# A change to a kernel

A Trainium2 kernel in raw Bass for eight cores. Each change is traced through the code before it is run; then its result is given, and at the end why.

## The inputs

From the reference program:

~~~python
kernel_name = 'mk_recurrent_d1_jaxref_2048_e7dc9e'
def setup_inputs(seed: int = 0):
    np.random.seed(seed)
    _w = jnp.asarray
    def _L0_attn_setup():
        import jax, jax.numpy as jnp
        import numpy as np
        import math
        DIM = 2048
        NUM_HEADS = 32
        HEAD_DIM = DIM // NUM_HEADS
        SEQ_LEN = 2048
        BATCH = 2
        ROPE_BASE = 10000.0
        def apply_rope(inputs, positions):
            head_dim = inputs.shape[-1]
            fraction = 2.0 * jnp.arange(head_dim // 2, dtype=inputs.dtype) / head_dim
            timescale = ROPE_BASE ** fraction
            sinusoid = positions[:, None] / timescale[None, None, :]
            sinusoid = sinusoid[..., None]
            sin = jnp.sin(sinusoid)
            cos = jnp.cos(sinusoid)
            first, second = jnp.split(inputs, 2, axis=-1)
            return jnp.concatenate([first * cos - second * sin, second * cos + first * sin], axis=-1)
        key = jax.random.key(seed)
        ks = jax.random.split(key, 9)
        s = 0.02
        inp = {'x': jax.random.normal(ks[0], (BATCH, SEQ_LEN, DIM), dtype=jnp.float32), 'wq_w': jax.random.normal(ks[1], (DIM, DIM), dtype=jnp.float32) * s, 'wq_b': jnp.zeros((DIM,), dtype=jnp.float32), 'wk_w': jax.random.normal(ks[2], (DIM, DIM), dtype=jnp.float32) * s, 'wk_b': jnp.zeros((DIM,), dtype=jnp.float32), 'wv_w': jax.random.normal(ks[3], (DIM, DIM), dtype=jnp.float32) * s, 'wv_b': jnp.zeros((DIM,), dtype=jnp.float32), 'wo_w': jax.random.normal(ks[4], (DIM, DIM), dtype=jnp.float32) * s, 'wo_b': jnp.zeros((DIM,), dtype=jnp.float32)}
        return inp
    _L0_attn_in = _L0_attn_setup()
    def _L0_ffn_setup():
        import jax, jax.numpy as jnp
        import numpy as np
        EPS = 1e-08
        def _quantize(w):
            gamma = jnp.mean(jnp.abs(w))
            return jnp.clip(jnp.round(w / (gamma + EPS)), -1.0, 1.0)
        def _bitlinear(x, w):
            return jnp.matmul(x, _quantize(w).T)
        key = jax.random.key(seed)
        k1, k2, k3, k4 = jax.random.split(key, 4)
        d, h = (2048, 5632)
        x = jax.random.normal(k1, (4, 2048, d), dtype=jnp.float32)
        w1 = jax.random.normal(k2, (h, d), dtype=jnp.float32)
        w2 = jax.random.normal(k3, (h, d), dtype=jnp.float32)
        w3 = jax.random.normal(k4, (d, h), dtype=jnp.float32)
        return {'x': x, 'w1': w1, 'w2': w2, 'w3': w3}
    _L0_ffn_in = _L0_ffn_setup()
    _d = {
        "L0_attn_x": _L0_attn_in["x"],
        "L0_attn_wq_w": _L0_attn_in["wq_w"],
        "L0_attn_wq_b": _L0_attn_in["wq_b"],
        "L0_attn_wk_w": _L0_attn_in["wk_w"],
        "L0_attn_wk_b": _L0_attn_in["wk_b"],
        "L0_attn_wv_w": _L0_attn_in["wv_w"],
        "L0_attn_wv_b": _L0_attn_in["wv_b"],
        "L0_attn_wo_w": _L0_attn_in["wo_w"],
        "L0_attn_wo_b": _L0_attn_in["wo_b"],
        "L0_ffn_w1": _L0_ffn_in["w1"],
        "L0_ffn_w2": _L0_ffn_in["w2"],
        "L0_ffn_w3": _L0_ffn_in["w3"],
    }
    _x0 = _d["L0_attn_x"]
    _d["L0_attn_x"] = jax.random.normal(jax.random.fold_in(jax.random.key(seed), 1), (8, 2048, 2048), dtype=_x0.dtype)
    del _x0
    return _d
~~~

## The kernel

This version passes the check below. Parts that the changes do not touch are left out, as marked.

~~~python
import contextlib
import numpy as np
import ml_dtypes
import concourse.bass as bass
import concourse.mybir as mybir
from concourse.bass_utils import run_bass_kernel_spmd
F32 = mybir.dt.float32
BF16 = mybir.dt.bfloat16
AF = mybir.ActivationFunctionType
ALU = mybir.AluOpType
AX = mybir.AxisListType
ESZ = {F32: 4, BF16: 2}
class Cfg:
    def __init__(self, L=2048, NH=32, H=5632):
        self.L = L
        self.NH = NH
        self.HD = 64
        self.D = NH * self.HD
        self.H = H
        self.LT = L // 128
        self.DT = self.D // 128
        self.HT = H // 128
        self.OC = self.D // 512
        self.QB = L // 512
class Region:
# ... lines 26 to 29 left out
        self.cur = 0
    def take(self, name, sh, dt):
        nb = (sh[1] * ESZ[dt] + 63) & ~63
        assert self.cur + nb <= self.size, f"{name}: region overflow {self.cur + nb} > {self.size}"
        t = self.nc.alloc_sbuf_tensor_at(name, sh, dt, offset=self.base + self.cur)
        self.cur += nb
        return t
    def reset(self):
        self.cur = 0
def build_nc(cfg: Cfg):
    L, D, H, NH = cfg.L, cfg.D, cfg.H, cfg.NH
    LT, DT, HT, OC, QB = cfg.LT, cfg.DT, cfg.HT, cfg.OC, cfg.QB
    nc = bass.Bass("TRN2", target_bir_lowering=False, detect_race_conditions=False)
    es = contextlib.ExitStack()
    x_in = nc.dram_tensor("x", [L, D], F32, kind="ExternalInput")
    w_in = {m: nc.dram_tensor(m, [D, D], F32, kind="ExternalInput") for m in ("wq", "wk", "wv", "wo")}
# ... lines 46 to 52 stand in the diff
    id_c = nc.dram_tensor("id_c", [128, 128], BF16, kind="ExternalInput")
    out_t = nc.dram_tensor("out", [L, D], F32, kind="ExternalOutput")
    wbf = {m: nc.dram_tensor(f"{m}_bf", [D, D], BF16, kind="Internal") for m in ("wq", "wk", "wv", "wo")}
    xnT_sc = nc.dram_tensor("xnT_sc", [D, L], BF16, kind="Internal")
# ... lines 57 to 81 stand in the diff
    RC = Region(nc, C_OFF, C_SZ)
    id_sb = SB("id_sb", [128, 128], BF16)
    ones_r = SB("ones_r", [1, 128], BF16)
    ones_rf = SB("ones_rf", [1, 128], F32)
# ... lines 86 to 93 stand in the diff
    th_t = SB("th_t", [1, 4], F32)
    thv = SB("thv", [128, 3], F32)
    nthv = SB("nthv", [128, 3], F32)
# ... lines 97 to 116 left out
    RB.cur = max(RB.cur, p1_end)
# ... lines 118 to 121 left out
    sqf = RB.take("sqf", [128, 512], BF16)
    rtmp2 = RB.take("rtmp2", [128, 512], BF16)
    wXT = [RC.take("wXT0", [128, DT * 512], BF16), RC.take("wXT1", [128, DT * 512], BF16)]
# ... lines 125 to 173 stand in the diff
        pstr = [PA("pstr0", [128, 1024], BF16), PA("pstr1", [128, 1024], BF16)]
# ... lines 175 to 187 left out
        ps5 = [PC("ps50", [128, 512]), PC("ps51", [128, 512])]
# ... lines 189 to 200 stand in the diff
    d_wxt = [SEM("d_wxt0"), SEM("d_wxt1")]
    d_bias = [SEM("d_bias0"), SEM("d_bias1")]
# ... lines 203 to 227 stand in the diff
    a_sd = SEM("a_ln_sqrt")
    p_tr = SEM("p_transposed")
    v_gr = SEM("v_gamma_reduced")
    v_th = SEM("v_threshold")
# ... lines 232 to 234 left out
    v_ro = SEM("v_rope")
# ... lines 236 to 245 stand in the diff
    p_sc = SEM("p_scores")
    a_ex = SEM("a_exp")
    v_mk = SEM("v_masked")
    p_cm = SEM("p_context")
    v_nv = SEM("v_normalised")
    p_bc = SEM("p_broadcast")
# ... lines 252 to 261 stand in the diff
    MAT = ("q", "k", "v")
# ... lines 263 to 272 stand in the diff
    for (n, qb, kt0) in TASKS:
        MK.append(MK[-1] + (2 if kt0 >= 4 * qb else 0))
# ... lines 275 to 277 left out
    for gi in range(2):
# ... lines 279 to 307 stand in the diff
        e.dma_start(out=sin_sb[:, :], in_=sin_c.ap()).then_inc(d_sin, 16)
        for gi in range(3 * OC):
            m, oc, wb = "w" + MAT[gi // OC], gi % OC, gi % 2
# ... lines 311 to 313 left out
            for dt in range(DT):
                e.dma_start(out=wXT[wb][:, dt * 512:(dt + 1) * 512],
                            in_=wbf[m].ap()[oc * 512:(oc + 1) * 512, dt * 128:(dt + 1) * 128],
                            transpose=True).then_inc(d_wxt[wb], 16)
# ... lines 318 to 327 left out
        for b in range(2):
            e.wait_ge(d_qkst[b], 16 * OC * LT)
# ... lines 330 to 336 left out
        for gi in range(NT + 2):
            if gi < NT and gi % 40 == 0 and gi // 40 + 1 < NH // 2:
                pm = gi // 40
# ... lines 340 to 363 stand in the diff
                e.wait_ge(p_o, LT * (oc - 1))
            for dt in range(DT):
                e.dma_start(out=woT[oc % 2][:, dt * 512:(dt + 1) * 512],
# ... lines 367 to 413 stand in the diff
                src, cw = gamma_src(j)
# ... lines 415 to 427 stand in the diff
                u = gi * LT + lt
# ... lines 429 to 446 left out
                    e.activation(sqf[:, :], qr[u % 2][:, :], AF.Square).then_inc(a_n2, 1)
# ... lines 448 to 456 stand in the diff
        e.wait_ge(v_nm, 9)
        for gi in range(NT + 2):
            if gi < NT:
                n, qb, kt0 = TASKS[gi]
                e.wait_ge(p_sc, gi + 1)
                if gi >= 3:
# ... lines 463 to 498 stand in the diff
                u = gi * LT + lt
                if gi == 0:
# ... lines 501 to 503 left out
                    for half in range(2):
                        if lt >= 1:
                            e.wait_ge(v_ln, LNS * (lt - 1) + 10 + half)
                        for j in range(8):
                            dt = half * 8 + j
                            ins = e.transpose(pstr[half][:, j * 128:(j + 1) * 128],
# ... lines 510 to 546 left out
        for gi in range(NT + 2):
            if gi < NT:
# ... lines 549 to 555 left out
                for j in range(2):
                    kt = kt0 + j
                    ins = e.matmul(psS[gi % 3][:, j * 512:(j + 1) * 512],
# ... lines 559 to 561 left out
            if gi >= 2:
# ... lines 563 to 572 left out
                for j in range(2):
                    kt = kt0 + j
                    vsl = bass.AP(VBUF, kt * (NH * 65) + n * 65, [[LT * NH * 65, 128], [1, 65]])
                    ins = e.matmul(psc[:, :], vsl, expb[g % 3][:, j * 512:(j + 1) * 512],
# ... lines 577 to 582 left out
        e.wait_ge(a_ex, NT)
        for oc in range(OC):
            for lt in range(LT):
# ... lines 586 to 589 left out
                if u >= 2:
                    e.wait_ge(v_o, u - 1)
                for dt in range(DT):
                    e.matmul(ps5[u % 2][:, :], CTX[:, dt * L + lt * 128:dt * L + lt * 128 + 128],
# ... lines 594 to 636 stand in the diff
                cw = gamma_src(j)[1]
# ... lines 638 to 655 stand in the diff
        e.memset(ones64[64:65, :], 1.0).then_inc(v_ms, 1)
# ... lines 657 to 659 left out
        for gi in range(3 * OC):
            oc = gi % OC
            for lt in range(LT):
# ... lines 663 to 728 left out
                else:
# ... lines 730 to 733 left out
                    vdst = bass.AP(VBUF, lt * (NH * 65) + oc * 8 * 65, [[LT * NH * 65, 128], [65, 8], [1, 64]])
                    e.wait_ge(p_mm, u + 1)
                    e.tensor_copy(vdst, pqkv[u % 3][:, :]).then_inc(v_vv, 1)
# ... lines 737 to 745 stand in the diff
                    if m >= 1:
                        e.wait_ge(v_th, 4 * m)
                    e.tensor_reduce(gacc[:, NGJ + m:NGJ + m + 1], gacc[:, GB[m]:GB[m + 1]],
                                    AX.X, ALU.add).then_inc(v_th, 1)
                    e.wait_ge(p_th, 2 * m + 1)
                    e.tensor_scalar(th_t[0:1, m:m + 1], pg[:, :], 0.5 / ne, 0.5e-8,
                                    ALU.mult, ALU.add).then_inc(v_th, 1)
                    e.wait_ge(p_th, 2 * m + 2)
                    e.tensor_copy(thv[:, m:m + 1], pb2[:, :]).then_inc(v_th, 1)
                    e.wait_ge(v_th, 4 * m + 3)
                    e.tensor_scalar_mul(nthv[:, m:m + 1], thv[:, m:m + 1], -1.0).then_inc(v_th, 1)
        for lt in range(LT):
# ... lines 758 to 776 left out
        for gi in range(NT + 2):
# ... lines 778 to 785 left out
            if gi >= 2:
                g = gi - 2
                n, qb, kt0 = TASKS[g]
                if kt0 + 2 == 4 * qb + 4:
                    q = n * QB + qb
                    e.wait_ge(p_cm, g + 1)
                    if q >= 1:
                        e.wait_ge(p_bc, q)
                    e.reciprocal(rcs[64:65, :], psc[64:65, :]).then_inc(v_nv, 1)
                    e.wait_ge(p_bc, q + 1)
                    if q >= 1:
                        e.wait_ge(v_nv, 3 * q)
                    e.tensor_copy(bcs[:, :], psbc[:, :]).then_inc(v_nv, 1)
                    e.wait_ge(v_nv, 3 * q + 2)
# ... lines 800 to 818 stand in the diff
                e.wait_ge(p_cm, NT)
# ... lines 820 to 871 stand in the diff
            oc = gi % OC
            if gi >= 2:
                e.wait_ge(p_mm, LT * (gi - 1))
            e.dma_start(out=bias_sl[gi % 2][0:1, :],
                        in_=b_in["b" + MAT[gi // OC]].ap()[0:1, oc * 512:(oc + 1) * 512]).then_inc(d_bias[gi % 2], 16)
            for lt in range(LT):
                u = gi * LT + lt
                if gi == 0:
                    e.wait_ge(v_ln, LNS * (lt + 1))
                    e.dma_start(out=bass.AP(xnT_sc, lt * 128, [[L, 128], [128 * L, DT], [1, 128]]),
                                in_=bass.AP(XNT, lt * 128, [[DT * L, 128], [L, DT], [1, 128]])).then_inc(d_xnt, 16)
                if gi < 2 * OC:
# ... lines 884 to 897 left out
                    e.tensor_tensor(tC, qeB, co, ALU.mult).then_inc(g_ro, 1)
                    e.tensor_tensor(tD, qeA, si, ALU.mult).then_inc(g_ro, 1)
# ... lines 900 to 903 left out
                    e.tensor_tensor(qrB, tC, tD, ALU.add).then_inc(g_ro, 1)
                    e.wait_ge(v_ro, 5 * u + 3)
                    e.wait_ge(g_ro, 3 * u + 3)
# ... lines 907 to 966 stand in the diff
        def _(e):
            sp_program(e)
        @block.scalar
        def _(e):
            act_program(e)
        @block.tensor
        def _(e):
            pe_program(e)
        @block.vector
        def _(e):
            dve_program(e)
        @block.gpsimd
        def _(e):
            pool_program(e)
    return nc
def make_consts(cfg: Cfg):
    L, NH, LT = cfg.L, cfg.NH, cfg.LT
# ... lines 984 to 991 left out
    sin_c = np.ascontiguousarray(
        sin.reshape(LT, 128, NH).transpose(1, 0, 2).reshape(128, LT * NH)
    ).astype(ml_dtypes.bfloat16)
# ... lines 995 to 1000 stand in the diff
    common = {
        "wq": np.ascontiguousarray(wq_, np.float32),
        "wk": np.ascontiguousarray(wk_, np.float32),
        "wv": np.ascontiguousarray(wv_, np.float32),
        "wo": np.ascontiguousarray(wo_, np.float32),
        "bq": np.ascontiguousarray(bq_, np.float32).reshape(1, -1),
# ... lines 1007 to 1015 stand in the diff
# ... lines 1016 to 1021 left out
def kernel(L0_attn_x, L0_attn_wq_w, L0_attn_wq_b, L0_attn_wk_w, L0_attn_wk_b,
           L0_attn_wv_w, L0_attn_wv_b, L0_attn_wo_w, L0_attn_wo_b,
           L0_ffn_w1, L0_ffn_w2, L0_ffn_w3):
    cfg = Cfg()
# ... lines 1026 to 1032 left out
~~~

## The check

Each version is built for the chip and then run in the instruction-level simulator with its race detector on. The run must end, and the outputs must be finite and agree with the reference within bounds. A version can fail by a data race, a semaphore race, a deadlock, NaN or inf, wrong values, a read of memory that it has not written, or a refusal by the build. The simulator fills memory that was never written with NaN and refuses most reads of bytes that still belong to an earlier tile. The race detector takes semaphore waits and drains, with what follows from them, as order. Queue order serves between TensorE's matmuls and transposes, except in the row-tile case below; on another engine it does not order a compute instruction's write after an earlier compute instruction's read, whatever the distance. It also counts as data races, when nothing orders them, two engines on one PSUM bank and 32-partition quadrant, reads included; two matmuls from different row tiles of one tiling mode into one bank and quadrant; and two Pool instructions in which different Q7 cores both read or both write the same 16 partitions, the cores being counted from each operand's start partition. A wait on an engine's compute instruction covers its earlier compute instructions. Most reads of SBUF or PSUM bytes last written under another tensor's name are refused, padding included.

## Change 1, to the kernel above

~~~diff
--- before.py
+++ after.py
@@ -46,7 +46,7 @@
     b_in = {m: nc.dram_tensor(m, [1, D], F32, kind="ExternalInput") for m in ("bq", "bk", "bv", "bo")}
     w1 = nc.dram_tensor("w1", [H, D], F32, kind="ExternalInput")
     w2 = nc.dram_tensor("w2", [H, D], F32, kind="ExternalInput")
-    w3 = nc.dram_tensor("w3", [D, H], F32, kind="ExternalInput")
+    w3 = nc.dram_tensor("w3", [H, D], F32, kind="ExternalInput")
     cos_c = nc.dram_tensor("cos_c", [128, LT * NH], BF16, kind="ExternalInput")
     sin_c = nc.dram_tensor("sin_c", [128, LT * NH], BF16, kind="ExternalInput")
     ut_c = nc.dram_tensor("ut_c", [128, 896], BF16, kind="ExternalInput")
@@ -57,25 +57,17 @@
     q_sc = nc.dram_tensor("q_sc", [L, D], BF16, kind="Internal")
     k_sc = nc.dram_tensor("k_sc", [L, D], BF16, kind="Internal")
     s_sc = nc.dram_tensor("s_sc", [L, D], BF16, kind="Internal")
-    w1q = nc.dram_tensor("w1q", [H, D], BF16, kind="Internal")
-    w2q = nc.dram_tensor("w2q", [H, D], BF16, kind="Internal")
-    w3q = nc.dram_tensor("w3q", [D, H], BF16, kind="Internal")
-    w1qT = nc.dram_tensor("w1qT", [H // 256, D * 256], BF16, kind="Internal")
-    w2qT = nc.dram_tensor("w2qT", [H // 256, D * 256], BF16, kind="Internal")
-    w3qT = nc.dram_tensor("w3qT", [D // 512, H * 512], BF16, kind="Internal")
+    hid_sc = nc.dram_tensor("hid_sc", [LT * 128, HT * 128], BF16, kind="Internal")
     def SB(n, sh, dt):
         return es.enter_context(nc.sbuf_tensor(n, sh, dt))
     def SEM(n):
         return es.enter_context(nc.semaphore(n))
-    TOP = nc.sbuf_top
+    C_SZ = 2 * DT * 1024 + 2 * (LT * NH * 2) + 2048
     A_SZ = DT * L * 2
-    B_SZ = max(HT * 1024 * 2, ((LT * NH * 65 * 2 + 63) & ~63) + 22528, 16 * D + 8 * H)
-    P4RC = H * 2 + 1024 + 1024 + 1792 + 6 * L * 2
-    C_SZ = max(max(2 * DT * 1024 + 2 * (LT * NH * 2) + 2048, P4RC) + 8192 + 4096 + 512,
-               3 * DT * 512 + 2048, 2 * HT * 512 + 8192)
-    A_OFF = TOP - A_SZ
-    B_OFF = A_OFF - B_SZ
-    C_OFF = B_OFF - C_SZ
+    B_SZ = A_SZ + 3 * 8192 + 4 * 4096
+    C_OFF = (nc.sbuf_top - C_SZ - A_SZ - B_SZ) // 64 * 64
+    A_OFF = C_OFF + C_SZ
+    B_OFF = A_OFF + A_SZ
     nc.sbuf_top = C_OFF
     RA = Region(nc, A_OFF, A_SZ)
     RB = Region(nc, B_OFF, B_SZ)
@@ -86,8 +78,7 @@
     ones_cf = SB("ones_cf", [128, 1], F32)
     GW = 1024
     NG1 = HT * (D // GW)
-    W3G = (H + GW - 1) // GW
-    NG3 = DT * W3G
+    NG3 = HT * (D // GW)
     NGJ = 2 * NG1 + NG3
     GB = [0, NG1, 2 * NG1, NGJ]
     gacc = SB("gacc", [128, NGJ + 4], F32)
@@ -125,49 +116,40 @@
     cos_sb = RC.take("cos_sb", [128, LT * NH], BF16)
     sin_sb = RC.take("sin_sb", [128, LT * NH], BF16)
     bias_sl = [RC.take("bias_sl0", [1, 512], BF16), RC.take("bias_sl1", [1, 512], BF16)]
-    RC.cur = max(RC.cur, P4RC)
-    dch = [RC.take("dch0", [128, 1024], F32), RC.take("dch1", [128, 1024], F32)]
-    q2a = RC.take("q2a", [128, 1024], BF16)
-    q2c = RC.take("q2c", [128, 1024], BF16)
     RA.reset()
     CTX = RA.take("CTX", [128, DT * L], BF16)
     RB.cur = vb_save
     expb = [RB.take(f"expb{i}", [128, 1024], BF16) for i in range(3)]
     RC.reset()
-    H2 = H // 2
-    rpb = [RC.take(f"rpb_{i}", [128, H2], BF16) for i in range(2)]
     rcs = RC.take("rcs", [128, 512], BF16)
     bcs = RC.take("bcs", [64, 512], BF16)
     ut_sb = RC.take("ut_sb", [128, 896], BF16)
     qtb = [RC.take(f"qtb{i}", [128, L], BF16) for i in range(3)]
     ktb = [RC.take(f"ktb{i}", [128, L], BF16) for i in range(3)]
-    W3W = H // 4
-    w3ch_rel = RB.cur
-    w3ch = RB.take("w3ch", [128, W3W], F32)
-    w3qa = RB.take("w3qa", [128, W3W], BF16)
-    w3qc = RB.take("w3qc", [128, W3W], BF16)
-    D2 = D // 2
-    rpb3 = [RB.take(f"rpb3_{i}", [128, D2], BF16) for i in range(2)]
-    RB.cur = 0
-    woT = [RB.take("woT0", [128, DT * 512], BF16), RB.take("woT1", [128, DT * 512], BF16)]
-    stile = [RB.take("st0", [128, 512], BF16), RB.take("st1", [128, 512], BF16)]
-    bias5 = [RB.take("bias5_0", [1, 512], BF16), RB.take("bias5_1", [1, 512], BF16)]
-    RA.reset()
-    RB.cur = 0
     RC.reset()
-    XNT2 = RA.take("XNT2", [128, DT * L], BF16)
-    HIDT = RB.take("HIDT", [128, HT * 1024], BF16)
-    w12b = [RC.take(f"w12b{i}", [128, DT * 256], BF16) for i in range(3)]
-    sgb = RC.take("sgb", [128, 256], BF16)
-    x2b = RC.take("x2b", [128, 256], BF16)
-    RC.cur = 0
-    w3b = [RC.take(f"w3b_{i}", [128, HT * 256], BF16) for i in range(2)]
-    RC.cur = max(RC.cur, 3 * ((DT * 512 + 63) & ~63) + 2 * 512)
-    gb6 = RC.take("gb6", [128, 256], BF16)
-    sob = [RC.take("sob0", [128, 256], BF16), RC.take("sob1", [128, 256], BF16)]
-    xob = [RC.take("xob0", [128, 256], F32), RC.take("xob1", [128, 256], F32)]
-    oub = [RC.take("oub0", [128, 256], F32), RC.take("oub1", [128, 256], F32)]
-    sgf6 = RC.take("sgf6", [128, 256], F32)
+    woT = [RC.take("woT0", [128, DT * 512], BF16), RC.take("woT1", [128, DT * 512], BF16)]
+    stile = [RC.take("st0", [128, 512], BF16), RC.take("st1", [128, 512], BF16)]
+    bias5 = [RC.take("bias5_0", [1, 512], BF16), RC.take("bias5_1", [1, 512], BF16)]
+    HH = HT // 2
+    w3a = [nc.alloc_sbuf_tensor_at(f"w3a{i}", [128, 1024], BF16,
+                                   offset=(A_OFF + i * 2048 if i < 32 else C_OFF + (i - 32) * 2048)) for i in range(HT)]
+    RC.cur = 12 * 2048
+    w3s = [RC.take(f"w3s{i}", [128, 512], F32) for i in range(2)]
+    hidb = [RC.take(f"hidb{i}", [128, 512], BF16) for i in range(4)]
+    sgb = [RC.take(f"sgb{i}", [128, 512], F32) for i in range(2)]
+    RB.reset()
+    XNT2 = RB.take("XNT2", [128, DT * L], BF16)
+    stg = [RB.take(f"stg{i}", [128, DT * 128], F32) for i in range(3)]
+    wb = [RB.take(f"wb{i}", [128, DT * 128], BF16) for i in range(4)]
+    RB.reset()
+    w3b = [RB.take(f"w3b{i}", [128, 1024], BF16) for i in range(32)]
+    hch = [RB.take(f"hch{i}", [128, HH * 128], BF16) for i in range(3)]
+    xob = RB.take("xob", [128, 1024], F32)
+    sob = RB.take("sob", [128, 1024], BF16)
+    RB.cur = A_SZ + 3 * 8192
+    w3b += [RB.take(f"w3b{i}", [128, 1024], BF16) for i in range(32, 40)]
+    RC.cur = 12 * 2048 + 2 * 2048
+    w3b += [RC.take(f"w3b{i}", [128, 1024], BF16) for i in range(40, HT)]
     with contextlib.ExitStack() as ps_a:
         def PA(n, sh, dt=F32):
             return ps_a.enter_context(nc.psum_tensor(n, sh, dt))
@@ -189,12 +171,12 @@
     with contextlib.ExitStack() as ps_d:
         def PD(n, sh):
             return ps_d.enter_context(nc.psum_tensor(n, sh, F32))
-        p61 = [PD(f"p61_{i}", [128, 512]) for i in range(2)]
-        p62 = [PD(f"p62_{i}", [128, 512]) for i in range(2)]
+        px1 = [PD(f"px1_{i}", [128, 512]) for i in range(4)]
+        px2 = [PD(f"px2_{i}", [128, 512]) for i in range(4)]
     with contextlib.ExitStack() as ps_e:
         def PE_(n, sh):
             return ps_e.enter_context(nc.psum_tensor(n, sh, F32))
-        p63 = [PE_(f"p63_{i}", [128, 2048]) for i in range(2)]
+        po = [PE_(f"po_{i}", [128, 1024]) for i in range(4)]
     d_id, d_cos, d_sin, d_ut = SEM("d_id"), SEM("d_cos"), SEM("d_sin"), SEM("d_ut")
     d_cast = {m: SEM("d_cast_" + m) for m in ("wq", "wk", "wv", "wo")}
     d_x = [SEM("d_x0"), SEM("d_x1")]
@@ -203,25 +185,19 @@
     d_gch = [SEM("d_gch0"), SEM("d_gch1")]
     d_xnt = SEM("d_xnt_st")
     d_qkst = [SEM("d_qkst0"), SEM("d_qkst1")]
-    d_dch = [SEM("d_dch0"), SEM("d_dch1")]
-    d_wqst = SEM("d_wqst")
-    d_rpb = [SEM("d_rpb0"), SEM("d_rpb1")]
-    d_rpst = [SEM("d_rpst0"), SEM("d_rpst1")]
-    d_w3ch = SEM("d_w3ch")
-    d_w3st = SEM("d_w3st")
-    d_rp3 = [SEM("d_rp30"), SEM("d_rp31")]
-    d_rp3st = [SEM("d_rp3st0"), SEM("d_rp3st1")]
     d_qt = [SEM(f"d_qt{i}") for i in range(3)]
     d_kt = [SEM(f"d_kt{i}") for i in range(3)]
     d_wo = [SEM("d_wo0"), SEM("d_wo1")]
     d_b5 = [SEM("d_b50"), SEM("d_b51")]
     d_sst = [SEM("d_sst0"), SEM("d_sst1")]
     d_xnt2 = SEM("d_xnt2")
-    d_w12 = [SEM(f"d_w12{i}") for i in range(3)]
-    d_w3b = [SEM("d_w3b0"), SEM("d_w3b1")]
-    d_xob = [SEM("d_xob0"), SEM("d_xob1")]
-    d_sob = [SEM("d_sob0"), SEM("d_sob1")]
-    d_out = [SEM("d_out0"), SEM("d_out1")]
+    d_stg = [SEM(f"d_stg{i}") for i in range(3)]
+    d_w3s = [SEM("d_w3s0"), SEM("d_w3s1")]
+    d_hst = [SEM(f"d_hid_st{i}") for i in range(4)]
+    d_hch = [SEM(f"d_hch{i}") for i in range(3)]
+    d_xob = SEM("d_xob")
+    d_sob = SEM("d_sob")
+    d_out = SEM("d_out")
     v_ms = SEM("v_memsets")
     v_ln = SEM("v_ln")
     a_sq = SEM("a_ln_square")
@@ -236,10 +212,6 @@
     g_ro = SEM("g_rope")
     a_n2 = SEM("a_qk_square")
     v_vv = SEM("v_v_evicted")
-    a_qa = SEM("a_w12_sign")
-    v_qt = SEM("v_w12_ternary")
-    a_w3 = SEM("a_w3_sign")
-    v_w3 = SEM("v_w3_ternary")
     v_nm = SEM("v_bound")
     p_nm = SEM("p_bound")
     a_nm = SEM("a_bound")
@@ -252,10 +224,11 @@
     p_o = SEM("p_oproj")
     v_o = SEM("v_oproj")
     p_f1, p_f2 = SEM("p_x1"), SEM("p_x2")
+    v_q = SEM("v_w12_ternary")
+    v_q3 = SEM("v_w3_ternary")
     a_sg = SEM("a_sigmoid")
-    v_x2 = SEM("v_x2")
     v_hd = SEM("v_hidden")
-    p_w = SEM("p_down")
+    p_hc = SEM("p_down")
     a_g = SEM("a_silu")
     v_sg = SEM("v_gated")
     v_ou = SEM("v_out")
@@ -263,10 +236,6 @@
     invD = 1.0 / D
     LNS = 11
     NMS = 6 + LT
-    NQJ = 2 * HT * 2
-    NRP = 2 * DT * 2
-    NW3Q = DT * 4
-    NW3R = HT * 2
     TASKS = [(n, qb, kt0) for n in range(NH) for qb in range(QB) for kt0 in range(0, 4 * qb + 4, 2)]
     NT = len(TASKS)
     MK = [0]
@@ -279,29 +248,20 @@
         G_AFTER[gi] = min(30, NGJ - gj)
         gj += G_AFTER[gi]
     G_AFTER[2] = NGJ - gj
-    NEARLY = 10 * (3 * OC - 3)
-    BG = ([("quant", j) for j in range(NEARLY, NQJ)] + [("repack", r) for r in range(NRP)]
-          + [("w3q", k) for k in range(NW3Q)] + [("w3r", r) for r in range(NW3R)])
-    def background(tick):
-        if tick % 15:
-            return []
-        return BG[(tick // 15 - 1) * 8:(tick // 15) * 8]
-    assert (NT + 2) // 15 * 8 >= len(BG)
+    NW = 2 * HT
+    NU = HT * 4
+    NP = HT * 4
+    NN = 2 * LT
+    NK = 2 * NN
     def gamma_src(j):
-        if j < 2 * NG1:
-            wsrc = w1 if j < NG1 else w2
-            jj = j % NG1
-            return wsrc.ap()[(jj // 2) * 128:(jj // 2) * 128 + 128, (jj % 2) * GW:(jj % 2) * GW + GW], GW
-        jj = j - 2 * NG1
-        c0 = (jj % W3G) * GW
-        cw = min(GW, H - c0)
-        return w3.ap()[(jj // W3G) * 128:(jj // W3G) * 128 + 128, c0:c0 + cw], cw
-    def quant_slice(j, a, b):
-        t = a if j < NQJ // 2 else b
-        jj = j % (NQJ // 2)
-        return t.ap()[(jj // 2) * 128:(jj // 2) * 128 + 128, (jj % 2) * 1024:(jj % 2) * 1024 + 1024]
-    def w3_slice(k, t):
-        return t.ap()[(k // 4) * 128:(k // 4) * 128 + 128, (k % 4) * W3W:(k % 4) * W3W + W3W]
+        wsrc = (w1, w2, w3)[j // NG1]
+        jj = j % NG1
+        return wsrc.ap()[(jj // 2) * 128:(jj // 2) * 128 + 128, (jj % 2) * GW:(jj % 2) * GW + GW], GW
+    def w3_piece(j):
+        half, ht, q = j // (2 * HT), (j // 2) % HT, j % 2
+        return ht, half * 1024 + q * 512, (w3a, w3b)[half][ht][:, q * 512:(q + 1) * 512]
+    def out_slice(n, t):
+        return t.ap()[(n % LT) * 128:(n % LT) * 128 + 128, (n // LT) * 1024:(n // LT) * 1024 + 1024]
     def sp_program(e):
         e.dma_start(out=id_sb[:, :], in_=id_c.ap()).then_inc(d_id, 16)
         e.dma_start(out=cos_sb[:, :], in_=cos_c.ap()).then_inc(d_cos, 16)
@@ -340,24 +300,8 @@
                 if pm >= 2:
                     e.wait_ge(p_sc, (pm - 1) * 40)
                 qk_loads(pm + 1)
-            for kind, r in background(gi + 1):
-                if kind == "repack":
-                    mi, dt, hf = r // (2 * DT), (r // 2) % DT, r % 2
-                    e.wait_ge(d_wqst, 16 * (NQJ // 2) * (mi + 1))
-                    if r >= 2:
-                        e.wait_ge(d_rpst[r % 2], 16 * (r // 2))
-                    e.dma_start(out=rpb[r % 2][:, 0:H2],
-                                in_=(w1q, w2q)[mi].ap()[hf * H2:(hf + 1) * H2, dt * 128:(dt + 1) * 128],
-                                transpose=True).then_inc(d_rpb[r % 2], 16)
-                elif kind == "w3r":
-                    ht, hf = r // 2, r % 2
-                    e.wait_ge(d_w3st, 16 * NW3Q)
-                    if r >= 2:
-                        e.wait_ge(d_rp3st[r % 2], 16 * (r // 2))
-                    e.dma_start(out=rpb3[r % 2][:, 0:D2],
-                                in_=w3q.ap()[hf * D2:(hf + 1) * D2, ht * 128:(ht + 1) * 128],
-                                transpose=True).then_inc(d_rp3[r % 2], 16)
-        e.wait_ge(p_cm, NT)
+        e.wait_ge(v_nv, 3 * NH * QB)
+        e.wait_ge(p_bc, NH * QB)
         e.wait_ge(d_cast["wo"], 16)
         for oc in range(OC):
             if oc >= 2:
@@ -367,47 +311,59 @@
                             in_=wbf["wo"].ap()[oc * 512:(oc + 1) * 512, dt * 128:(dt + 1) * 128],
                             transpose=True).then_inc(d_wo[oc % 2], 16)
         e.wait_ge(d_xnt, 16 * LT)
-        e.wait_ge(p_o, OC * LT)
         for dt in range(DT):
             e.dma_start(out=XNT2[:, dt * L:(dt + 1) * L],
                         in_=xnT_sc.ap()[dt * 128:(dt + 1) * 128, :]).then_inc(d_xnt2, 16)
-        e.wait_ge(v_nv, 3 * NH * QB)
-        e.wait_ge(v_mk, MK[NT])
-        for b in range(2):
-            e.wait_ge(d_rpst[b], 16 * (NRP // 2))
-            e.wait_ge(d_rp3st[b], 16 * (NW3R // 2))
-        for lb in range(2):
-            for hc in range(HT // 2):
-                for k in range(2):
-                    i = (lb * (HT // 2) + hc) * 2 + k
-                    if i >= 3:
-                        e.wait_ge((p_f1, p_f2)[(i - 3) % 2], 4 * ((i - 3) // 2 + 1))
-                    if lb == 1 and hc == 0:
-                        e.wait_ge(p_w, 8)
-                    e.dma_start(out=w12b[i % 3][:, :],
-                                in_=bass.AP((w1qT, w2qT)[k], hc * (D * 256),
-                                            [[256, 128], [128 * 256, DT], [1, 256]])).then_inc(d_w12[i % 3], 16)
-            for ob2 in range(4):
-                y = lb * 4 + ob2
-                for h in range(2):
-                    if ob2 == 0:
-                        e.wait_ge(p_f1, 88 * (lb + 1))
-                        e.wait_ge(p_f2, 88 * (lb + 1))
-                        e.wait_ge(v_hd, 176 * (lb + 1))
-                    elif y >= 1:
-                        e.wait_ge(p_w, 2 * y)
-                    e.dma_start(out=w3b[h][:, :],
-                                in_=bass.AP(w3qT, ob2 * (H * 512) + h * (HT // 2) * 128 * 512,
-                                            [[512, 128], [128 * 512, HT // 2], [1, 512]])).then_inc(d_w3b[h], 16)
-                for ltq in range(2):
-                    for i8 in range(8):
-                        n = ((lb * 4 + ob2) * 2 + ltq) * 8 + i8
-                        lo = lb * 1024 + (ltq * 4 + i8 // 2) * 128
-                        ob = ob2 * 2 + i8 % 2
-                        if n >= 2:
-                            e.wait_ge(v_ou, n - 1)
-                        e.dma_start(out=xob[n % 2][:, :],
-                                    in_=x_in.ap()[lo:lo + 128, ob * 256:(ob + 1) * 256]).then_inc(d_xob[n % 2], 16)
+        def w12_load(i):
+            if i >= 3:
+                e.wait_ge(v_q, 2 * (i - 2))
+            e.dma_start(out=stg[i % 3][:, :],
+                        in_=(w1, w2)[i % 2].ap()[(i // 2) * 128:(i // 2) * 128 + 128, :]).then_inc(d_stg[i % 3], 16)
+        def w3_load(j):
+            ht, c0, _ = w3_piece(j)
+            if j >= 2:
+                e.wait_ge(v_q3, 2 * (j - 1))
+            e.dma_start(out=w3s[j % 2][:, :],
+                        in_=w3.ap()[ht * 128:(ht + 1) * 128, c0:c0 + 512]).then_inc(d_w3s[j % 2], 16)
+        def hid_load(k):
+            lt, half = (k // 2) % LT, k % 2
+            e.wait_ge(d_hst[lt // 4], 16 * (HH if k == 0 else HT))
+            if k < 3:
+                e.wait_ge(v_q, 2 * NW)
+            else:
+                e.wait_ge(p_hc, k - 2)
+            e.dma_start(out=hch[k % 3][:, :],
+                        in_=hid_sc.ap()[lt * 128:(lt + 1) * 128,
+                                        half * HH * 128:(half + 1) * HH * 128]).then_inc(d_hch[k % 3], 16)
+        for i in range(3):
+            w12_load(i)
+        e.wait_ge(p_o, OC * LT)
+        e.wait_ge(d_sst[0], 16 * (OC * LT // 2))
+        e.wait_ge(d_sst[1], 16 * (OC * LT // 2))
+        w3_load(0)
+        w3_load(1)
+        for ht in range(HT):
+            for k in range(2):
+                if 2 * ht + 3 + k < NW:
+                    w12_load(2 * ht + 3 + k)
+                w3_load(2 * ht + 2 + k)
+        for k in range(3):
+            hid_load(k)
+        for n in range(NN):
+            if n < LT:
+                for j in range(2 * HT + 2 + n * 6, min(2 * HT + 2 + n * 6 + 6, NP)):
+                    w3_load(j)
+            if n >= 1:
+                e.wait_ge(d_out, 16 * n)
+            else:
+                e.wait_ge(v_q, 2 * NW)
+            e.dma_start(out=xob[:, :], in_=out_slice(n, x_in)).then_inc(d_xob, 16)
+            if n >= 1:
+                e.wait_ge(v_sg, n)
+            e.dma_start(out=sob[:, :], in_=out_slice(n, s_sc)).then_inc(d_sob, 16)
+            for k in (2 * n + 3, 2 * n + 4):
+                if k < NK:
+                    hid_load(k)
     def act_program(e):
         def gamma_loads(j0, k):
             for j in range(j0, j0 + k):
@@ -415,13 +371,6 @@
                 if j >= 2:
                     e.wait_ge(v_gr, j - 1)
                 e.dma_start(out=gch[j % 2][:, 0:cw], in_=src).then_inc(d_gch[j % 2], 16)
-        def quant(j):
-            e.wait_ge(d_dch[j % 2], 16 * (j // 2 + 1))
-            e.wait_ge(v_th, 4 * (j // (NQJ // 2)) + 4)
-            if j >= 1:
-                e.wait_ge(v_qt, 2 * j)
-            e.activation(q2a[:, :], dch[j % 2][:, :], AF.Sign,
-                         bias=nthv[:, j // (NQJ // 2):j // (NQJ // 2) + 1]).then_inc(a_qa, 1)
         gj = 0
         for gi in range(3 * OC):
             for lt in range(LT):
@@ -448,9 +397,6 @@
             if gi < 3:
                 gamma_loads(gj, G_AFTER[gi])
                 gj += G_AFTER[gi]
-            else:
-                for j in range(10 * (gi - 3), 10 * (gi - 2)):
-                    quant(j)
         for i in range(2):
             e.wait_ge(v_nm, 3 + i)
             e.activation(mx[:, 2 + i:3 + i], mx[:, i:i + 1], AF.Sqrt).then_inc(a_nm, 1)
@@ -463,36 +409,40 @@
                     e.wait_ge(p_cm, gi - 2)
                 e.activation(expb[gi % 3][:, :], psS[gi % 3][:, :], AF.Exp,
                              bias=negm[:, n:n + 1], scale=0.125).then_inc(a_ex, 1)
-            for kind, k in background(gi + 1):
-                if kind == "quant":
-                    quant(k)
-                elif kind == "w3q":
-                    e.wait_ge(d_w3ch, 16 * (k + 1))
-                    if k >= 1:
-                        e.wait_ge(v_w3, 2 * k)
-                    e.activation(w3qa[:, :], w3ch[:, :], AF.Sign, bias=nthv[:, 2:3]).then_inc(a_w3, 1)
         for oc in range(OC):
             for lt in range(LT):
                 u = oc * LT + lt
                 e.wait_ge(v_o, u + 1)
                 e.dma_start(out=s_sc.ap()[lt * 128:(lt + 1) * 128, oc * 512:(oc + 1) * 512],
                             in_=stile[u % 2][:, :]).then_inc(d_sst[u % 2], 16)
-        for lb in range(2):
-            for f in range(88 * lb, 88 * lb + 88):
-                for sub in range(2):
-                    e.wait_ge(p_f1, f + 1)
-                    if 2 * f + sub >= 1:
-                        e.wait_ge(v_hd, 2 * f + sub)
-                    e.activation(sgb[:, :], p61[f % 2][:, sub * 256:sub * 256 + 256], AF.Sigmoid,
-                                 scale=0.5).then_inc(a_sg, 1)
-            for t in range(8 * lb, 8 * lb + 8):
-                for i8 in range(8):
-                    n = t * 8 + i8
-                    e.wait_ge(p_w, t + 1)
-                    if n >= 1:
-                        e.wait_ge(v_sg, n)
-                    e.activation(gb6[:, :], p63[t % 2][:, i8 * 256:i8 * 256 + 256], AF.Silu,
-                                 scale=0.5).then_inc(a_g, 1)
+        def hid_store(u):
+            ht, lb = u // 4, u % 4
+            e.wait_ge(v_hd, u + 1)
+            e.dma_start(out=bass.AP(hid_sc, lb * 4 * 128 * HT * 128 + ht * 128,
+                                    [[HT * 128, 128], [128 * HT * 128, 4], [1, 128]]),
+                        in_=hidb[lb][:, :].rearrange("p (a c) -> p a c", a=4)).then_inc(d_hst[lb], 16)
+        for u in range(NU):
+            e.wait_ge(p_f1, u + 1)
+            if u >= 2:
+                e.wait_ge(v_hd, u - 1)
+            elif u == 0:
+                e.wait_ge(d_sst[0], 16 * (OC * LT // 2))
+                e.wait_ge(d_sst[1], 16 * (OC * LT // 2))
+                e.wait_ge(p_o, OC * LT)
+            e.activation(sgb[u % 2][:, :], px1[u % 4][:, :], AF.Sigmoid).then_inc(a_sg, 1)
+            if u >= 1:
+                hid_store(u - 1)
+        hid_store(NU - 1)
+        def out_store(n):
+            e.wait_ge(v_ou, n + 1)
+            e.dma_start(out=out_slice(n, out_t), in_=xob[:, :]).then_inc(d_out, 16)
+        for n in range(NN):
+            e.wait_ge(p_hc, 2 * (n + 1))
+            e.activation(po[n % 4][:, :], po[n % 4][:, :], AF.Silu).then_inc(a_g, 1)
+            if n >= 1:
+                out_store(n - 1)
+        out_store(NN - 1)
+        e.wait_ge(d_out, 16 * NN)
     def pe_program(e):
         for gi in range(3 * OC):
             for lt in range(LT):
@@ -594,43 +544,40 @@
                              woT[oc % 2][:, dt * 512:(dt + 1) * 512], start=(dt == 0), stop=False)
                 e.matmul(ps5[u % 2][:, :], ones_r[:, :], bias5[oc % 2][0:1, :],
                          start=False, stop=True).then_inc(p_o, 1)
-        for lb in range(2):
-            for f in range(88 * lb, 88 * lb + 88):
-                hc, htl, ls = f // 4, (f // 2) % 2, f % 2
-                lo = lb * 1024 + ls * 512
-                if f == 0:
-                    e.wait_ge(d_xnt2, 16 * DT)
-                    e.wait_ge(v_o, OC * LT)
-                if f == 88:
-                    e.wait_ge(a_g, 64)
-                for k, (pp, sem) in enumerate(((p61, p_f1), (p62, p_f2))):
-                    i = hc * 2 + k
-                    if f % 4 == 0:
-                        e.wait_ge(d_w12[i % 3], 16 * (i // 3 + 1))
-                    if f % 88 >= 2:
-                        e.wait_ge(v_hd, 2 * (f - 1))
-                    for dt in range(DT):
-                        ins = e.matmul(pp[f % 2][:, :],
-                                       w12b[i % 3][:, dt * 256 + htl * 128:dt * 256 + htl * 128 + 128],
-                                       XNT2[:, dt * L + lo:dt * L + lo + 512],
-                                       start=(dt == 0), stop=(dt == DT - 1))
-                    ins.then_inc(sem, 1)
-            for t in range(8 * lb, 8 * lb + 8):
-                y, ltq = t // 2, t % 2
-                e.wait_ge(v_hd, 176 * (lb + 1))
-                if t >= 2:
-                    e.wait_ge(a_g, 8 * (t - 1))
-                for h in range(2):
-                    e.wait_ge(d_w3b[h], 16 * (y + 1))
-                    for htl in range(HT // 2):
-                        ht = h * (HT // 2) + htl
-                        for lt4 in range(4):
-                            ltl = ltq * 4 + lt4
-                            ins = e.matmul(p63[t % 2][:, lt4 * 512:(lt4 + 1) * 512],
-                                           HIDT[:, ht * 1024 + ltl * 128:ht * 1024 + ltl * 128 + 128],
-                                           w3b[h][:, htl * 512:(htl + 1) * 512],
-                                           start=(ht == 0), stop=(ht == HT - 1))
-                ins.then_inc(p_w, 1)
+        e.wait_ge(d_xnt2, 16 * DT)
+        e.wait_ge(v_o, OC * LT)
+        for u in range(NU):
+            ht, lb = u // 4, u % 4
+            for k, (pp, sem) in enumerate(((px1, p_f1), (px2, p_f2))):
+                i = 2 * ht + k
+                if lb == 0:
+                    e.wait_ge(v_q, 2 * (i + 1))
+                if u >= 4:
+                    e.wait_ge(v_hd, u - 3)
+                for dt in range(DT):
+                    ins = e.matmul(pp[u % 4][:, :], wb[i % 4][:, dt * 128:(dt + 1) * 128],
+                                   XNT2[:, dt * L + lb * 512:dt * L + (lb + 1) * 512],
+                                   start=(dt == 0), stop=(dt == DT - 1))
+                ins.then_inc(sem, 1)
+        e.wait_ge(v_hd, NU)
+        for n in range(NN):
+            if n == LT:
+                e.wait_ge(v_q3, 2 * NP)
+            elif n == 0:
+                e.wait_ge(v_q3, NP)
+            if n >= 4:
+                e.wait_ge(v_ou, n - 3)
+            for half in range(2):
+                k = 2 * n + half
+                e.wait_ge(d_hch[k % 3], 16 * (k // 3 + 1))
+                for h in range(HH):
+                    ht = half * HH + h
+                    for c in range(2):
+                        ins = e.matmul(po[n % 4][:, c * 512:(c + 1) * 512],
+                                       hch[k % 3][:, h * 128:(h + 1) * 128],
+                                       (w3a, w3b)[n // LT][ht][:, c * 512:(c + 1) * 512],
+                                       start=(ht == 0), stop=(ht == HT - 1))
+                ins.then_inc(p_hc, 1)
     def dve_program(e):
         def gamma_reduce(j0, k):
             for j in range(j0, j0 + k):
@@ -638,18 +585,6 @@
                 e.wait_ge(d_gch[j % 2], 16 * (j // 2 + 1))
                 e.tensor_reduce(gacc[:, j:j + 1], gch[j % 2][:, 0:cw], AX.X, ALU.add,
                                 apply_absolute_value=True).then_inc(v_gr, 1)
-        def quant(j):
-            m = j // (NQJ // 2)
-            e.wait_ge(d_dch[j % 2], 16 * (j // 2 + 1))
-            if j >= 1:
-                e.wait_ge(d_wqst, 16 * j)
-            e.wait_ge(v_th, 4 * m + 4)
-            e.tensor_scalar(q2c[:, :], dch[j % 2][:, :], nthv[:, m:m + 1], 2.0,
-                            ALU.is_ge, ALU.mult).then_inc(v_qt, 1)
-            e.wait_ge(a_qa, j + 1)
-            e.wait_ge(v_qt, 2 * j + 1)
-            e.scalar_tensor_tensor(q2c[:, :], q2c[:, :], -1.0, q2a[:, :],
-                                   ALU.add, ALU.add).then_inc(v_qt, 1)
         e.memset(ones_r[:, :], 1.0).then_inc(v_ms, 1)
         e.memset(ones_rf[:, :], 1.0).then_inc(v_ms, 1)
         e.memset(ones_cf[:, :], 1.0).then_inc(v_ms, 1)
@@ -737,9 +672,6 @@
             if gi < 3:
                 gamma_reduce(gj, G_AFTER[gi])
                 gj += G_AFTER[gi]
-            else:
-                for j in range(10 * (gi - 3), 10 * (gi - 2)):
-                    quant(j)
             if gi == 2:
                 for m, ne in enumerate((H * D, H * D, D * H)):
                     e.wait_ge(v_gr, NGJ)
@@ -800,19 +732,6 @@
                     e.tensor_tensor(CTX[(n % 2) * 64:(n % 2) * 64 + 64,
                                         (n // 2) * L + qb * 512:(n // 2) * L + (qb + 1) * 512],
                                     psc[0:64, :], bcs[:, :], ALU.mult).then_inc(v_nv, 1)
-            for kind, k in background(gi + 1):
-                if kind == "quant":
-                    quant(k)
-                elif kind == "w3q":
-                    e.wait_ge(d_w3ch, 16 * (k + 1))
-                    if k >= 1:
-                        e.wait_ge(d_w3st, 16 * k)
-                    e.tensor_scalar(w3qc[:, :], w3ch[:, :], nthv[:, 2:3], 2.0,
-                                    ALU.is_ge, ALU.mult).then_inc(v_w3, 1)
-                    e.wait_ge(a_w3, k + 1)
-                    e.wait_ge(v_w3, 2 * k + 1)
-                    e.scalar_tensor_tensor(w3qc[:, :], w3qc[:, :], -1.0, w3qa[:, :],
-                                           ALU.add, ALU.add).then_inc(v_w3, 1)
         for u in range(OC * LT):
             e.wait_ge(p_o, u + 1)
             if u == 0:
@@ -820,52 +739,56 @@
             if u >= 2:
                 e.wait_ge(d_sst[u % 2], 16 * (u // 2))
             e.tensor_copy(stile[u % 2][:, :], ps5[u % 2][:, :]).then_inc(v_o, 1)
-        for lb in range(2):
-            for f in range(88 * lb, 88 * lb + 88):
-                ht, ls = (f // 2) % HT, f % 2
-                for sub in range(2):
-                    k = 2 * f + sub
-                    e.wait_ge(p_f2, f + 1)
-                    if k >= 1:
-                        e.wait_ge(v_hd, k)
-                    e.tensor_scalar_mul(x2b[:, :], p62[f % 2][:, sub * 256:sub * 256 + 256],
-                                        0.5).then_inc(v_x2, 1)
-                    if k == 0:
-                        e.wait_ge(d_sst[0], 16 * (OC * LT // 2))
-                        e.wait_ge(d_sst[1], 16 * (OC * LT // 2))
-                        e.wait_ge(d_rp3st[0], 16 * (NW3R // 2))
-                        e.wait_ge(d_rp3st[1], 16 * (NW3R // 2))
-                        e.wait_ge(p_o, OC * LT)
-                    if lb == 1 and f == 88:
-                        e.wait_ge(p_w, 8)
-                    e.wait_ge(a_sg, k + 1)
-                    e.wait_ge(v_x2, k + 1)
-                    e.tensor_mul(HIDT[:, ht * 1024 + ls * 512 + sub * 256:ht * 1024 + ls * 512 + sub * 256 + 256],
-                                 sgb[:, :], x2b[:, :]).then_inc(v_hd, 1)
-            for n in range(64 * lb, 64 * lb + 64):
-                e.wait_ge(a_g, n + 1)
-                e.wait_ge(d_sob[n % 2], 16 * (n // 2 + 1))
-                if n >= 1:
-                    e.wait_ge(v_ou, n)
-                e.tensor_mul(sgf6[:, :], gb6[:, :], sob[n % 2][:, :]).then_inc(v_sg, 1)
-                e.wait_ge(d_xob[n % 2], 16 * (n // 2 + 1))
-                e.wait_ge(v_sg, n + 1)
-                if n >= 2:
-                    e.wait_ge(d_out[n % 2], 16 * (n // 2))
-                e.tensor_add(oub[n % 2][:, :], sgf6[:, :], xob[n % 2][:, :]).then_inc(v_ou, 1)
+        def w12_quant(i):
+            k = i % 2
+            e.wait_ge(d_stg[i % 3], 16 * (i // 3 + 1))
+            if i >= 4:
+                e.wait_ge((p_f1, p_f2)[k], 4 * (i // 2 - 1))
+            e.tensor_scalar(wb[i % 4][:, :], stg[i % 3][:, :], nthv[:, k:k + 1], 1.0,
+                            ALU.is_ge, ALU.subtract).then_inc(v_q, 1)
+            e.wait_ge(v_q, 2 * i + 1)
+            e.scalar_tensor_tensor(wb[i % 4][:, :], stg[i % 3][:, :], thv[:, k:k + 1], wb[i % 4][:, :],
+                                   ALU.is_gt, ALU.add).then_inc(v_q, 1)
+        def w3_quant(j):
+            dst = w3_piece(j)[2]
+            e.wait_ge(d_w3s[j % 2], 16 * (j // 2 + 1))
+            e.tensor_scalar(dst, w3s[j % 2][:, :], nthv[:, 2:3], 1.0,
+                            ALU.is_ge, ALU.subtract).then_inc(v_q3, 1)
+            e.wait_ge(v_q3, 2 * j + 1)
+            e.scalar_tensor_tensor(dst, w3s[j % 2][:, :], thv[:, 2:3], dst,
+                                   ALU.is_gt, ALU.add).then_inc(v_q3, 1)
+        e.wait_ge(v_th, 12)
+        w12_quant(0)
+        w12_quant(1)
+        e.wait_ge(p_o, OC * LT)
+        e.wait_ge(d_sst[0], 16 * (OC * LT // 2))
+        e.wait_ge(d_sst[1], 16 * (OC * LT // 2))
+        for u in range(NU):
+            ht, lb = u // 4, u % 4
+            e.wait_ge(p_f2, u + 1)
+            e.wait_ge(a_sg, u + 1)
+            if u >= 4:
+                e.wait_ge(d_hst[lb], 16 * ht)
+            e.tensor_tensor(hidb[lb][:, :], sgb[u % 2][:, :], px2[u % 4][:, :], ALU.mult).then_inc(v_hd, 1)
+            if lb < 2:
+                if 2 * ht + 2 + lb < NW:
+                    w12_quant(2 * ht + 2 + lb)
+            else:
+                w3_quant(2 * ht + lb - 2)
+        for b in range(4):
+            e.wait_ge(d_hst[b], 16 * HT)
+        e.wait_ge(p_f2, NU)
+        for n in range(NN):
+            if n < LT:
+                for j in range(2 * HT + n * 6, min(2 * HT + n * 6 + 6, NP)):
+                    w3_quant(j)
+            e.wait_ge(a_g, n + 1)
+            e.wait_ge(d_sob, 16 * (n + 1))
+            e.tensor_tensor(po[n % 4][:, :], po[n % 4][:, :], sob[:, :], ALU.mult).then_inc(v_sg, 1)
+            e.wait_ge(d_xob, 16 * (n + 1))
+            e.wait_ge(v_sg, n + 1)
+            e.tensor_tensor(xob[:, :], po[n % 4][:, :], xob[:, :], ALU.add).then_inc(v_ou, 1)
     def pool_program(e):
-        def quant_load(j):
-            if j >= 2:
-                e.wait_ge(a_qa, j - 1)
-                e.wait_ge(v_qt, 2 * (j - 2) + 1)
-            e.dma_start(out=dch[j % 2][:, :], in_=quant_slice(j, w1, w2)).then_inc(d_dch[j % 2], 16)
-        def quant(j):
-            if j == 0:
-                quant_load(0)
-            if j + 1 < NQJ:
-                quant_load(j + 1)
-            e.wait_ge(v_qt, 2 * j + 2)
-            e.dma_start(out=quant_slice(j, w1q, w2q), in_=q2c[:, :]).then_inc(d_wqst, 16)
         for m in ("wq", "wk", "wv", "wo"):
             e.dma_start(out=wbf[m].ap(), in_=w_in[m].ap()).then_inc(d_cast[m], 16)
         for gi in range(3 * OC):
@@ -907,60 +830,13 @@
                     dst = q_sc if gi < OC else k_sc
                     e.dma_start(out=dst.ap()[lt * 128:(lt + 1) * 128, oc * 512:(oc + 1) * 512],
                                 in_=q_r[:, :]).then_inc(d_qkst[u % 2], 16)
-            if gi >= 3:
-                for j in range(10 * (gi - 3), 10 * (gi - 2)):
-                    quant(j)
-        e.wait_ge(v_nm, 9)
-        for gi in range(NT + 2):
-            for kind, k in background(gi + 1):
-                if kind == "quant":
-                    quant(k)
-                elif kind == "repack":
-                    mi, dt, hf = k // (2 * DT), (k // 2) % DT, k % 2
-                    e.wait_ge(d_rpb[k % 2], 16 * (k // 2 + 1))
-                    e.dma_start(out=bass.AP((w1qT, w2qT)[mi], dt * 128 * 256 + hf * (H2 // 256) * (D * 256),
-                                            [[256, 128], [D * 256, H2 // 256], [1, 256]]),
-                                in_=bass.AP(rpb[k % 2], 0, [[H2, 128], [256, H2 // 256], [1, 256]])
-                                ).then_inc(d_rpst[k % 2], 16)
-                elif kind == "w3q":
-                    if k >= 1:
-                        e.wait_ge(a_w3, k)
-                        e.wait_ge(v_w3, 2 * k - 1)
-                    e.dma_start(out=w3ch[:, :], in_=w3_slice(k, w3)).then_inc(d_w3ch, 16)
-                    e.wait_ge(v_w3, 2 * k + 2)
-                    e.dma_start(out=w3_slice(k, w3q), in_=w3qc[:, :]).then_inc(d_w3st, 16)
-                else:
-                    ht, hf = k // 2, k % 2
-                    e.wait_ge(d_rp3[k % 2], 16 * (k // 2 + 1))
-                    e.dma_start(out=bass.AP(w3qT, ht * 128 * 512 + hf * (D2 // 512) * (H * 512),
-                                            [[512, 128], [H * 512, D2 // 512], [1, 512]]),
-                                in_=bass.AP(rpb3[k % 2], 0, [[D2, 128], [512, D2 // 512], [1, 512]])
-                                ).then_inc(d_rp3st[k % 2], 16)
-        e.wait_ge(p_cm, NT)
+        e.wait_ge(v_nv, 3 * NH * QB)
+        e.wait_ge(p_bc, NH * QB)
         for oc in range(OC):
             if oc >= 2:
                 e.wait_ge(p_o, LT * (oc - 1))
             e.dma_start(out=bias5[oc % 2][0:1, :],
                         in_=b_in["bo"].ap()[0:1, oc * 512:(oc + 1) * 512]).then_inc(d_b5[oc % 2], 16)
-        def out_slice(n, t):
-            lb, ob2, ltq, i8 = n // 64, (n // 16) % 4, (n // 8) % 2, n % 8
-            lo = lb * 1024 + (ltq * 4 + i8 // 2) * 128
-            ob = ob2 * 2 + i8 % 2
-            return t.ap()[lo:lo + 128, ob * 256:(ob + 1) * 256]
-        def out_store(n):
-            e.wait_ge(v_ou, n + 1)
-            e.dma_start(out=out_slice(n, out_t), in_=oub[n % 2][:, :]).then_inc(d_out[n % 2], 16)
-        e.wait_ge(d_sst[0], 16 * (OC * LT // 2))
-        e.wait_ge(d_sst[1], 16 * (OC * LT // 2))
-        for n in range(128):
-            if n >= 2:
-                e.wait_ge(v_sg, n - 1)
-            e.dma_start(out=sob[n % 2][:, :], in_=out_slice(n, s_sc)).then_inc(d_sob[n % 2], 16)
-            if n >= 1:
-                out_store(n - 1)
-        out_store(127)
-        e.wait_ge(d_out[0], 16 * 64)
-        e.wait_ge(d_out[1], 16 * 64)
     with nc.allow_low_precision(reason="bf16 transposes and bf16 staging by design"), \
          nc.Block() as block:
         @block.sync
@@ -995,6 +871,9 @@
     ut = (np.arange(896)[None, :] >= 384 + np.arange(128)[:, None]).astype(ml_dtypes.bfloat16)
     ident = np.eye(128, dtype=ml_dtypes.bfloat16)
     return cos_c, sin_c, ut, ident
+def up_layout(cfg, w):
+    w = np.asarray(w, np.float32).reshape(cfg.HT, 128, cfg.DT, 128)
+    return np.ascontiguousarray(w.transpose(0, 3, 2, 1)).reshape(cfg.H, cfg.D)
 def make_in_maps(cfg, x_all, wq_, bq_, wk_, bk_, wv_, bv_, wo_, bo_, w1_, w2_, w3_,
                  n_cores):
     cos_c, sin_c, ut, ident = make_consts(cfg)
@@ -1007,9 +886,9 @@
         "bk": np.ascontiguousarray(bk_, np.float32).reshape(1, -1),
         "bv": np.ascontiguousarray(bv_, np.float32).reshape(1, -1),
         "bo": np.ascontiguousarray(bo_, np.float32).reshape(1, -1),
-        "w1": np.ascontiguousarray(w1_, np.float32),
-        "w2": np.ascontiguousarray(w2_, np.float32),
-        "w3": np.ascontiguousarray(w3_, np.float32),
+        "w1": up_layout(cfg, w1_),
+        "w2": up_layout(cfg, w2_),
+        "w3": np.ascontiguousarray(np.asarray(w3_, np.float32).T),
         "cos_c": cos_c, "sin_c": sin_c, "ut_c": ut, "id_c": ident,
     }
     xs = np.ascontiguousarray(np.asarray(x_all, np.float32))
~~~

### Trace

1. Hunks in diff order.
- `w3` becomes [H, D]. The DRAM scratches `w1q`..`w3qT` go and `hid_sc` [2048, 5632] arrives.
- Regions are resized and reordered as C, A, B.
- `NG3` becomes 88.
- `dch`, `rpb` and `w3ch` go; `woT`/`stile`/`bias5` move to RC and `XNT2` to RB. New buffers are `w3a`, `w3b`, `w3s`, `hidb`, `sgb`, `stg`, `wb`, `hch`, `xob`, `sob`.
- PSUM: `px1`, `px2` take 4 banks each; `po` is 4 tensors of 2 banks.
- New semaphores: `v_q`, `v_q3`, `d_stg`, `d_w3s`, `d_hst`, `d_hch`, `p_hc`. `d_xob`, `d_sob`, `d_out` become single.
- Background quantisation leaves the attention phase. SP, ACT, PE and DVE get new FFN tails. The host lays out w1, w2 and w3 anew.

2. Space, in bytes. C = 32768+2048+2048 = 36864. A = 65536. B = 65536+24576+16384 = 106496. The sum is 208896. The old sum was A 65536 + B 90112 + C 53248 = 208896, the same. `gacc` shrinks from 276 to 268 columns, so only the 64-byte rounding could cost anything. The fit is practically unchanged.

3. Region contents. In RC, phase one fills 36864 exactly, and attention needs 3840+24576 = 28416. `woT` 32768 + `stile` 2048 + `bias5` 2048 = 36864. FFN: `w3a` 32..43 at 0..24576, `w3s` to 28672, `hidb` to 32768, `sgb` to 36864. In RB, `XNT2` runs to 65536, `stg` to 90112, `wb` to 106496. Second use: `w3b` 0..31 to 65536, `hch` 3×5632 to 82432, `xob` to 86528, `sob` to 88576, `w3b` 32..39 at 90112..106496. `w3b` 40..43 lie at RC 28672..36864, over `hidb` and `sgb`. No assertion trips.

4. Does `woT` at RC 0 hit live attention buffers? SP first waits `v_nv` 3*NH*QB and `p_bc` NH*QB. The last `v_nv` covers `bcs` and the DVE mask reads of `ut_sb`; the last `p_bc` covers `rcs`, `qtb` and `ktb` reads on PE. `stile` covers the old `cos_sb`/`sin_sb`: DVE writes it after `p_o`, which follows `d_wo`, which follows SP's `d_qkst` waits, so Pool's rope is finished.

5. `XNT2` and `stg` load during the output projection over `VBUF` and `expb`. Their last readers are context matmuls, finished by `p_bc`. `wb[0]` and `wb[1]` lie at 90112 to 98304, where no earlier buffer lies, so `w12_quant(0)` and `(1)` may stand before the `p_o` wait.

6. Up-projection, first trips. `w12_load(3)` waits `v_q` 2, meaning quant 0. `w12_quant(4)` waits `p_f1` 4: `wb[0]` was last read by ht=0, whose fourth unit makes `p_f1` 4. Correct. PE for i waits `v_q` 2(i+1). `px1[u%4]` reuse waits `v_hd` u-3, i.e. unit u-4, whose multiply waited `a_sg`. All eight banks are distinct, so no collision.

7. Can SP's interleaving lock? At ht, SP issues `w12_load(2ht+3)`, then `w3_load(2ht+2)`, which needs w3 quant 2ht. DVE reaches that at lb=2, after w12 quants 2ht+2 and 2ht+3. Both are loaded by then. At ht=43 the w12 load is skipped, and w3 loads 88 and 89 need quants 86 and 87, which come at lb 2 and 3. It advances throughout.

8. `sgb`, `hidb` and `hid_sc`. ACT at u waits `v_hd` u-1, so unit u-2 has released `sgb[u%2]`. DVE at u>=4 waits `d_hst[lb]` 16*ht, i.e. the previous store; this also serialises each `d_hst` semaphore, so its intermediate values are unambiguous. `hid_store` puts hidden row p, token a*128+c at row lt*128+p, column ht*128+c. `hid_load` reads [hidden, token] blocks, a right stationary operand. k=0 needs columns 0..2815 only, hence HH = 22 stores.

9. `sgb` and `w3s` first writes. ACT u=0 waits both `d_sst` at 512 and `p_o` 64, freeing `stile` and `bias5`. SP waits `p_o` before `w3_load(0)`, and DVE before writing `w3a` over `CTX` and `woT`.

10. Second overlay. `hch`, `xob`, `sob` over `stg`: `hid_load` k<3 and n=0 wait `v_q` 2*NW = 176, after the last DVE read. `w3b` over `XNT2` and `wb`: DVE waits `p_f2` 176, and PE's earlier `p_f1` work is covered. `w3b` 42..43 over `sgb`: this is DVE writing what DVE itself read, which queue order does not settle. However DVE waits `d_hst[3]` 16*44, and that store waited `v_hd` 176. Ordered. The `hidb` reads by DMA end with the four `d_hst` waits.

11. Down phase counts. PE n=0 waits `v_q3` NP = 176, equal to 88 quants of two increments. n=16 waits 352. DVE quantises 88+6n.., reaching 175 at n=14. SP loads start at 90; `w3_load(95)` needs quant 93, within DVE's n=0 batch 88..93, before it waits `a_g`. Middle trip n=8: loads 138..143 need quants up to 141, in DVE batch 136..141.

12. Does `d_out` stall SP? SP at n waits 16n; store n-1 is issued in ACT trip n after `p_hc` 2n+2, needing hid pieces to 2n+1. SP had issued up to 2n+2 in trip n-1. Trip 31 needs pieces to 63, and 63 was issued at n=30. `d_xob`, `d_sob` and `d_out` each have one transfer in flight. Both `out_store(30)` and `out_store(31)` are issued.

13. `po` reuse waits `v_ou` n-3. The chunks c=0,1 are in separate banks, so each `start` clears its own. Silu in place reads and writes fp32 PSUM; DVE takes one PSUM and one SBUF input. `xob` waits `v_sg` n+1 for the read-after-write. The exp already reads two banks in one instruction; for writing two, the Trainium skill states no explicit VectorE/ScalarE limit, its one-bank rule being for matmul outputs.

14. Values. (w>=-t)-1, then +(w>t), gives -1, 0, 1. The old code held twice that, with 0.5 factors that are now removed from sigmoid, x2 and Silu. `up_layout` gives row ht*128+d, column dt*128+h, so `wb` slice dt is [d, h], matching `XNT2`. w3 transposed gives [hidden, D]. Gamma sums are permutation-proof, with 88 chunks each.

15. DMA dtypes: SP and ACT move equal types; the casting `bias5` load stays on Pool. `wb` is also a local integer name in `sp_program`, but SP does not index it as a list. Whether the left-out PE or DVE lines assign it cannot be seen.

16. Most removed waits concern removed buffers; SP's `p_o` wait before the `XNT2` loads goes because `XNT2` moved from region A to RB; `v_th` 12 replaces the per-matrix ones. The riskiest access is DVE's write of `w3b` 42..43 over `sgb`, closed by `e.wait_ge(d_hst[b], 16 * HT)`. No fault was found; the forecast is a pass, with residual risk in unseen lines.

Verdict before the run: it passes the check (chance of passing: 86 in 100).

### Result

The version passed the check. It also gave the right result on a Trainium2 chip.

## Why change 1 passed

A near version failed with a data race:

~~~text
RaceCondition: Single-core race (core 0)
WRITE(sgb0_134) without proper synchronization with prior op READ(st1_81) that updates d_sst1 to 512, but this WRITE only waited on d_sst1 >= 496. The prior op is SDMA packets on HWDGE queue of Activation (qActDynamicHW) engines 0,1,2,3,4,5,6,7,8,9,10,11,12,13,14,15 (#327 on engine 0).
Prior Instruction I-4986 : ACT DMACopy out=[dt.bfloat16@s_sc_set+3933696:[[2048, 128], [1, 512]]] in=[dt.bfloat16@st1_81_set:[[512, 128], [1, 512]]] queue=qActDynamicHW mode=Copy oob_is_err=True cce_op=AluOpType.bypass single_packet=False ant_dge_precooked=True  update:S[d_sst1]+=16
[cut]
~~~

From that version to this one:

~~~diff
--- before.py
+++ after.py
@@ -229,6 +229,5 @@
     a_sg = SEM("a_sigmoid")
     v_hd = SEM("v_hidden")
-    p_w = SEM("p_down")
-    p_hc = SEM("p_hidden_read")
+    p_hc = SEM("p_down")
     a_g = SEM("a_silu")
     v_sg = SEM("v_gated")
@@ -427,6 +426,8 @@
             if u >= 2:
                 e.wait_ge(v_hd, u - 1)
-            else:
-                e.wait_ge(d_sst[u % 2], 16 * (OC * LT // 2))
+            elif u == 0:
+                e.wait_ge(d_sst[0], 16 * (OC * LT // 2))
+                e.wait_ge(d_sst[1], 16 * (OC * LT // 2))
+                e.wait_ge(p_o, OC * LT)
             e.activation(sgb[u % 2][:, :], px1[u % 4][:, :], AF.Sigmoid).then_inc(a_sg, 1)
             if u >= 1:
@@ -437,5 +438,5 @@
             e.dma_start(out=out_slice(n, out_t), in_=xob[:, :]).then_inc(d_out, 16)
         for n in range(NN):
-            e.wait_ge(p_w, n + 1)
+            e.wait_ge(p_hc, 2 * (n + 1))
             e.activation(po[n % 4][:, :], po[n % 4][:, :], AF.Silu).then_inc(a_g, 1)
             if n >= 1:
@@ -578,5 +579,4 @@
                                        start=(ht == 0), stop=(ht == HT - 1))
                 ins.then_inc(p_hc, 1)
-            e.nop().then_inc(p_w, 1)
     def dve_program(e):
         def gamma_reduce(j0, k):
~~~

The tightest place is the first sigmoid write. `stile` occupies bytes 32768 to 34816 of region C (`st0`, then `st1`) and `bias5` the next 2048. The new `sgb[0]` is 2048 bytes from 32768, so it covers both `st0` and `st1`; `sgb[1]` covers both bias slots.

The near version waited `d_sst[u % 2]`, as if `sgb[0]` overlapped only `st0`. The message names exactly that: WRITE(sgb0) against READ(st1), which brings `d_sst1` to 512, with only 496 waited. The 496 is inherited: DVE at u=63 waits `d_sst[1]` for 16*31 before its copy, PE waits `v_o` 64, and ACT waits `p_f1`. The last store's read stays uncovered.

Here `elif u == 0:` waits both semaphores for 16*32 = 512, plus `p_o` 64, before any `sgb` write. Both stores' reads and the `bias5` reads are then over, also for `sgb[1]`, which comes later on ACT. The deciding rule comes from the check and the message: a wait for a count below the one that a DMA's completion brings does not cover that DMA's read. The Trainium skill's DMA page agrees that only the full increment means completion.

The near version also counted `p_w` on a `nop`; the PSUM page says this is no completion signal. This version waits `p_hc`, which sits on the matmul.

The trace in hindsight. The forecast was right. Step 9 decided the place the near version broke: it cites both `d_sst` at 512 and `p_o` 64 before the first sigmoid. It says only that these free `stile` and `bias5`, without stating that `sgb[0]` spans both `st0` and `st1`, though step 3's byte ranges give it.

The space total 208896, the 176 and 352 counts, the w3 load distances and the `hid_load` indices all recount.

Step 16 ranked `w3b` over `sgb` as riskiest; that closes as stated, while the near run points to the earlier overlay. Step 13's doubt about an engine writing two PSUM banks is settled for this kernel by the simulator pass and the correct chip result. Step 15 left unseen lines open, and the build settles them.

To carry over. When a buffer is laid over double-buffered DMA sources at a different slot size, work out in bytes which old slots each new slot covers, and check that the first write waits, itself or through another engine's waits, for the full final count of every one of their semaphores, not just the one with the same index.
